# A change to a kernel

A Trainium2 kernel in raw Bass. Each change is traced through the code before it is run; then its result is given, and at the end why.

## The inputs

From the reference program:

~~~python
kernel_name = 'mk_recurrent_d1_jaxref_r8_4ffe1e'
~~~

The reference program's inputs, by name, type and shape:

~~~text
L0_attn_hidden_states: float32 [1, 1024, 512]
L0_attn_q_a_w: float32 [512, 192]
L0_attn_q_a_norm_w: float32 [192]
L0_attn_q_b_w: float32 [192, 6144]
L0_attn_kv_a_w: float32 [512, 128]
L0_attn_kv_a_norm_w: float32 [64]
L0_attn_kv_b_w: float32 [64, 8192]
L0_attn_o_w: float32 [4096, 512]
L0_attn_idx_wq_w: float32 [512, 2048]
L0_attn_idx_wk_w: float32 [512, 128]
L0_attn_idx_weights_w: float32 [512, 16]
L0_ffn_W_base: float32 [512, 512]
L0_ffn_b_base: float32 [512]
L0_ffn_W_router: float32 [8, 512]
L0_ffn_lora_A: float32 [8, 16, 512]
L0_ffn_lora_B: float32 [8, 512, 16]
~~~

## The kernel

This version passes the check below. Parts that the changes do not touch are left out, as marked.

~~~python
from contextlib import ExitStack
# ... lines 2 to 7 stand in the diff
ALU = mybir.AluOpType
ACT = mybir.ActivationFunctionType
AX = mybir.AxisListType.X
P = 128
S, HID = 1024, 512
NT = S // P
GT = 4
GW = GT * P
NG = NT // GT
HC = HID // P
H, NOPE, ROPE, VD = 32, 128, 64, 128
QR, KVR = 192, 64
NP = H // 2
IH, ID, TOPK = 16, 128, 128
# ... lines 22 to 26 left out
IW_SCALE = float(IH) ** -0.5 * float(ID) ** -0.5
# ... lines 28 to 32 left out
ROUNDS = TOPK // 8
SLOTS = 4
TOP_INDEX = {4: 2, 5: 2}
# ... lines 36 to 42 stand in the diff
def extent(t):
    return (t + 1) * P
def acc_at(t):
# ... lines 46 to 71 left out
def rounds(per):
# ... lines 73 to 77 left out
    for n, (t, is_max) in enumerate(ops):
        before = [m for m in range(n) if ops[m] == (t, not is_max)]
        last = [m for m in range(len(ops)) if ops[m] == (t, not is_max)]
# ... lines 81 to 86 left out
def build(nc, A):
    with ExitStack() as ctx:
        def sb(name, shape, dt=F32):
            return ctx.enter_context(nc.sbuf_tensor(name, shape, dt))
# ... lines 91 to 93 left out
            return ctx.enter_context(nc.semaphore(name))
        psS = psum("psS", [P, 2, 1024])
        psT = psum("psT", [P, 2, 512])
# ... lines 97 to 112 stand in the diff
        iw = sb("iw", [P, NT, IH])
# ... lines 114 to 120 stand in the diff
        PTh = sb("PTh", [P, NBUF, 512], F16)
        PTl = sb("PTl", [P, NBUF, 512], F16)
        qAB = sb("qAB", [P, 2, GW])
        cT = ikT[:, 0:GW]
        m1 = ikT[:, GW:2 * GW]
        m2 = sb("m2", [P, GW])
        nmax = sb("nmax", [P, 2 * GT])
        den = sb("den", [P, 2 * GT])
# ... lines 129 to 133 left out
        wkv2 = sb("wkv2", [P, 1])
        def early(lo, n):
            return OT[:, lo:lo + n]
        at = 0
        xin = early(at, NT * HID).rearrange("p (t d) -> p t d", t=NT); at += NT * HID
        pj = early(at, NT * NPROJ).rearrange("p (t n) -> p t n", t=NT); at += NT * NPROJ
        xnT = early(at, HC * S).rearrange("p (c s) -> p c s", c=HC); at += HC * S
        wproj = early(at, HC * NPROJ).rearrange("p (c n) -> p c n", c=HC); at += HC * NPROJ
        ktab = early(at, NT * ROPE).rearrange("p (t a n) -> p t a n", t=NT, a=2); at += NT * ROPE
        wqb = early(at, QR); at += QR
# ... lines 144 to 158 stand in the diff
        WbT = Wc1[:, :].rearrange("p (c n) -> p c n", c=HC)
# ... lines 160 to 165 stand in the diff
            return (g + 1, 0) if g + 1 < NG else None
# ... lines 167 to 176 stand in the diff
        block = ctx.enter_context(nc.Block())
        def W(eng, s, v):
            if isinstance(v, int) and v <= 0:
# ... lines 180 to 182 left out
            eng.sem_inc(s_passed, 1)
        s_x = [sem(f"s_x{t}") for t in range(NT)]
# ... lines 185 to 193 stand in the diff
        def yout(t):
            return Sm[:, t % 2, HID:2 * HID]
        def load_head(sp, slot, h):
            sp.dma_start(hslot[slot][:, 0:QR + 2 * KVR],
                         A["headw"][bass.ds(h, 1)].rearrange("a p n -> p (a n)")).then_inc(s_wd[slot], 16)
            sp.dma_start(oslot[slot], A["o_w"][bass.ds(h * VD, VD), :]).then_inc(s_wd[slot], 16)
# ... lines 200 to 210 stand in the diff
                sp.dma_start(xin[:, t, :], A["x"][t * P:(t + 1) * P, :]).then_inc(s_x[t], 16)
                if t == 0:
                    sp.dma_start(wproj, A["wproj"].rearrange("(c p) n -> p c n", p=P)).then_inc(s_w, 16)
            sp.dma_start(wslot[:, 0, :, :], A["ik_w"].rearrange("(c p) n -> p c n", p=P)).then_inc(s_w2, 16)
# ... lines 215 to 222 stand in the diff
                if g:
                    sp.wait_ge(s_ikc, 2)
# ... lines 225 to 227 left out
                    sp.dma_start(xnT_dram, xnT.rearrange("p c s -> p (c s)")).then_inc(s_spill, 16)
                else:
                    sp.wait_ge(IX[1]["q"], IH)
                    load_index(sp, s, 0, 0)
# ... lines 232 to 237 stand in the diff
                        load_index(sp, s, slot, i * 2 + slot)
            sp.wait_ge(s_spill, 32)
# ... lines 240 to 262 stand in the diff
            sp.wait_ge(AT[1]["exp"], NP * 2 * GT)
            for t in range(NT):
                if t >= 2:
                    sp.wait_ge(s_fadd, t - 1)
                    sp.dma_start(A["out"][(t - 2) * P:(t - 1) * P, :], yout(t)).then_inc((s_fo0, s_fo1)[t % 2], 16)
                sp.dma_start(Sm[:, t % 2, 0:HID], A["x"][t * P:(t + 1) * P, :]).then_inc((s_fd0, s_fd1)[t % 2], 16)
            for t in range(NT - 2, NT):
                sp.wait_ge(s_fadd, t + 1)
                sp.dma_start(A["out"][t * P:(t + 1) * P, :], yout(t)).then_inc((s_fo0, s_fo1)[t % 2], 16)
# ... lines 272 to 274 left out
        def _(pool):
            nc.gpsimd.memset(ident[:, :], 0.0).then_inc(s_init, 1)
            nc.gpsimd.memset(acc[:, :], 0.0).then_inc(s_init, 1)
# ... lines 278 to 282 left out
            nc.gpsimd.affine_select(out=maskb[:, 0:P], in_=maskb[:, 0:P], compare_op=ALU.is_ge, fill=MASKED,
                                    base=0, pattern=[[-1, P]], channel_multiplier=1).then_inc(s_accz, 1)
            for t in range(1, NT):
                d = acc[:, acc_at(t) + t * P:acc_at(t) + (t + 1) * P]
                nc.gpsimd.affine_select(out=d, in_=d, compare_op=ALU.is_ge, fill=FUTURE,
                                        base=0, pattern=[[-1, P]], channel_multiplier=1).then_inc(s_accz, 1)
            G = nc.gpsimd
            np_ = [0]
            def link(ins):
                np_[0] += 1
                ins.then_inc(s_pool, 1)
# ... lines 294 to 300 stand in the diff
            link(G.tensor_tensor(kbuf[:, :, 0:KVR], latn, wk3, ALU.mult))
            link(G.tensor_tensor(kbuf[:, :, 128:192], latn, wk3, ALU.mult))
            link(G.tensor_copy(Vhl[:, :, 0, :], latn))
            link(G.tensor_tensor(Vhl[:, :, 1, :], latn, Vhl[:, :, 0, :], ALU.subtract))
            kp = pj[:, :, CPE:CPE + ROPE].rearrange("p t (i a) -> p t i a", a=2)
            ro = kbuf[:, :, KVR:KVR + ROPE].rearrange("p t (i a) -> p t i a", a=2)
            kt4 = ktmp.rearrange("p t (i a) -> p t i a", a=2)
# ... lines 308 to 312 left out
            link(G.tensor_tensor(ro[:, :, :, 0], ro[:, :, :, 0], kt4[:, :, :, 0], ALU.subtract))
            link(G.tensor_tensor(ro[:, :, :, 1], ro[:, :, :, 1], kt4[:, :, :, 1], ALU.add))
            link(G.tensor_tensor(qn, pj[:, :, 0:QR], rq.unsqueeze(2).broadcast_to([P, NT, QR]), ALU.mult))
            G.tensor_tensor(qn, qn, wqb.unsqueeze(1).broadcast_to([P, NT, QR]), ALU.mult).then_inc(s_kq, 1)
            def before(g, s, p, left):
                if not isinstance(p, int):
                    pool.wait_ge(s["sc"], p * 8 - left)
                elif g:
                    pool.wait_ge(AT[g - 1]["sc"], NP * 8 - left)
            def queries(g, s, cols, p):
                pool.wait_ge(s["m2"], p + 1)
                nc.gpsimd.tensor_tensor(m2[:, :], m2[:, :], ropeS[:, cols], ALU.mult).then_inc(s["rot"], 1)
                pool.wait_ge(s["cps"], p + 1)
                before(g, s, p, 4)
                own(pool)
                nc.gpsimd.tensor_copy(qAB[0:64, 0, :], cT[0:64, :]).then_inc(s["qa"], 1)
                pool.wait_ge(s["m1"], p + 1)
                pool.wait_ge(s["rot"], p + 1)
                nc.gpsimd.tensor_tensor(qAB[64:P, 0, :], m1[64:P, :], m2[64:P, :], ALU.add).then_inc(s["qa"], 1)
                before(g, s, p, 0)
# ... lines 333 to 345 stand in the diff
            n = len(tiles)
            def head(i, slot, first):
                act.wait_ge(s["q"], i * 2 + (slot + 1))
                if not first:
                    act.wait_ge(s["sc"], i * (2 * n) + (slot * n - n))
                nc.scalar.activation(qAB[:, slot, :], psT[:, slot, :], ACT.Copy).then_inc(s["qc"], 1)
                for k, t in enumerate(tiles):
                    idx = i * (2 * n) + (slot * n + k)
                    act.wait_ge(s["sc"], idx + 1)
                    if not (first and slot * n + k < 2):
                        act.wait_ge(s["acc"], idx - 1)
                    b = (slot * n + k) % 2
                    nc.scalar.activation(Sm[:, b, 0:extent(t)], psS[:, b, 0:extent(t)], ACT.Relu).then_inc(s["relu"], 1)
            if g == 0:
                act.wait_ge(IX[1]["acc"], IH * GT)
# ... lines 361 to 366 left out
        def _(act):
            act.wait_ge(s_mv, 1)
            nc.scalar.activation(small[:, 24:32], small[:, 16:24], ACT.Sqrt).then_inc(s_sd, 1)
            for t in range(NT):
                act.wait_ge(s_xt, t + 1)
                nc.scalar.activation(xnT[:, :, t * P:(t + 1) * P], psT[:, t % 2, :].rearrange("p (c n) -> p c n", c=HC),
                                     ACT.Copy).then_inc(s_xc, 1)
                act.wait_ge(s_pj, t + 1)
                nc.scalar.activation(pj[:, t, :], psO[:, t % 2, 0:NPROJ], ACT.Copy).then_inc(s_pjc, 1)
            act.wait_ge(s_sq, 1)
            nc.scalar.activation(small[:, 64:80], small[:, 48:64], ACT.Sqrt).then_inc(s_sd, 1)
            for k in range(2):
                act.wait_ge(s_ik, k + 1)
                nc.scalar.activation(ikT[:, k * 512:(k + 1) * 512], psS[:, 0, k * 512:(k + 1) * 512], ACT.Copy).then_inc(s_ikc, 1)
            act.wait_ge(s_rexp, 1)
            nc.scalar.activation(small[:, 88:152], small[:, 88:152], ACT.Exp).then_inc(s_rexp, 1)
            act_index(act, 1)
            for t in range(NT):
                act.wait_ge(s_kt, t + 1)
# ... lines 386 to 398 stand in the diff
                    nc.scalar.activation(Wc1[:, bass.ds(h * 64, 64)], psT[:, k % 2, 0:64], ACT.Copy).then_inc(s_wcc, 1)
# ... lines 400 to 412 stand in the diff
                chunks = plan(g)
                nch = len(chunks)
                def exp(p, j, first, last_of_prev=False):
                    act.wait_ge(s["masked"], p * 8 + (j + 1))
                    if not (first and j < 2):
                        act.wait_ge(s["pt"], transposed(g, p, j - 2))
                    if not first and j % GT == 0:
                        act.wait_ge(s["onrm"], p * 2 + (j // GT - 1))
# ... lines 421 to 430 stand in the diff
                                exp(p + 1, 0, False)
                        if kind == "c":
                            nxt = following(g, p, last)
                            if nxt:
                                act.wait_ge(AT[nxt[0]]["qp"], nxt[1] * 2 + 1)
                                act.wait_ge(s["qb"], p * 2 + 2)
                                nc.scalar.activation(cT[:, :], psT[:, bank, :], ACT.Copy).then_inc(AT[nxt[0]]["cps"], 1)
                        elif kind == "o" and not first:
                            act.wait_ge(s["otr"], p * 2 + (c - 1))
                            nc.scalar.activation(OT[:, bass.ds((p - 1) * S + (g * GW + c * GW // 2), GW // 2)],
                                                 psT[:, bank, 0:GW // 2], ACT.Copy).then_inc(s["ot"], 1)
                        elif kind == "chunk":
                            nb = chunks[c][5]
                            act.wait_ge(s["pt"], p * nch + (c + 1))
                            if not (first and c < NBUF):
                                act.wait_ge(s["on"], p * nch + (c - NBUF + 1))
                            nc.scalar.activation(PTh[:, c % NBUF, 0:nb * P], psT[:, bank, 0:nb * P], ACT.Copy).then_inc(s["hi"], 1)
                if g:
                    act.wait_ge(AT[0]["onrm"], 2 * NP)
                else:
# ... lines 451 to 459 stand in the diff
                    nc.scalar.activation(OT[:, at:at + GW // 2], psT[:, c, 0:GW // 2], ACT.Copy).then_inc(s["ot"], 1)
            for t in range(NT):
                act.wait_ge(s_gy, t + 1)
                nc.scalar.activation(Pr[:, t % 2, 0:HID], Pr[:, t % 2, HID:2 * HID], ACT.Exp, scale=-1.0).then_inc(s_ge, 1)
        @block.vector
        def _(dve):
            nv = [0]
            V = nc.vector
            def link(ins):
                nv[0] += 1
                ins.then_inc(s_vec, 1)
                dve.wait_ge(s_vec, nv[0])
# ... lines 472 to 548 left out
            for g in (1, 0):
# ... lines 550 to 552 left out
                def accumulate(i, slot, first):
                    head = i * 2 + slot
                    for k, t in enumerate(tiles):
                        idx = i * (2 * n) + (slot * n + k)
                        dve.wait_ge(s["relu"], idx + 1)
                        if not (first and slot == 0):
                            dve.wait_ge(s["acc"], idx - n + 1)
                        a = acc[:, acc_at(t):acc_at(t) + extent(t)]
                        sc = iw[:, t, head:head + 1] if isinstance(head, int) else iw[:, t, bass.ds(head, 1)]
                        V.scalar_tensor_tensor(a, Sm[:, (slot * n + k) % 2, 0:extent(t)], sc, a, ALU.mult, ALU.add).then_inc(s["acc"], 1)
                    if g == 0:
                        half = len(rounds(TOP_INDEX)) // 2
                        for op in range(half * slot, half * slot + half):
# ... lines 566 to 571 stand in the diff
                    accumulate(i, 0, False)
                    accumulate(i, 1, False)
            def rope(g, pe_out):
                own(dve)
                V.stream_shuffle(m2[:, :], pe_out, SWAP).then_inc(AT[g]["m2"], 1)
                V.tensor_tensor(m1[:, :], pe_out, ropeC[:, g * GW:(g + 1) * GW], ALU.mult).then_inc(AT[g]["m1"], 1)
            n = len(rounds(TOP_WEIGHTS))
            dve.wait_ge(IX[0]["acc"], IH * (GT - 1))
# ... lines 580 to 585 stand in the diff
                for op in range(n):
                    top(s_topw, TOP_WEIGHTS, i, op, False)
            dve.wait_ge(s_topw, n * (ROUNDS // 2))
            masks(s_mask0, range(1, LATE))
            dve.wait_ge(s_mask0, LATE - 1)
            for g in range(NG):
                s = AT[g]
# ... lines 593 to 595 left out
                def masked(p, j, first):
                    t = GT * g + j % GT
                    n = extent(t)
                    dve.wait_ge(s["sc"], p * 8 + (j + 1))
                    if not (first and j < 2):
                        dve.wait_ge(s["exp"], p * 8 + (j - 1))
# ... lines 602 to 608 left out
                    V.tensor_copy(osum[:, h, :, :], o[:, :, 1, :]).then_inc(s["ln"], 1)
                    dve.wait_ge(s["ln"], p * 6 + (3 * h + 2))
                    V.tensor_tensor(osum[:, h, :, :], o[:, :, 0, :], osum[:, h, :, :], ALU.add).then_inc(s["ln"], 1)
# ... lines 612 to 617 left out
                def body(p, first, last):
                    for u, (kind, c, j) in enumerate(seq):
                        bank = u % 2
                        if kind == "chunk" and (c == 0 or chunks[c - 1][0] != j):
                            if j < 6:
                                masked(p, j + 2, first)
                            elif not last:
                                masked(p + 1, j - 6, False)
                        if kind == "pe":
                            nxt = following(g, p, last)
                            if nxt:
                                dve.wait_ge(AT[nxt[0]]["qp"], nxt[1] * 2 + 2)
                                dve.wait_ge(s["qb"], p * 2 + 2)
                                rope(nxt[0], psT[:, bank, :])
                        elif kind == "chunk":
                            nb = chunks[c][5]
                            dve.wait_ge(s["hi"], p * nch + (c + 1))
                            V.tensor_tensor(PTl[:, c % NBUF, 0:nb * P], psT[:, bank, 0:nb * P], PTh[:, c % NBUF, 0:nb * P],
                                            ALU.subtract).then_inc(s["lo"], 1)
                            done = c - LAG
                            if done == nch // 2 - 1:
                                norm(p, 0, first)
                            elif done + nch == nch - 1 and not first:
                                norm(p - 1, 1, False)
                            every = 2 * GT // len(rounds(TOP_ATTEND))
                            if g == 0 and j % every == 0 and (c == 0 or chunks[c - 1][0] != j):
                                top(s_topa, TOP_ATTEND, p, j // every, first)
                if g:
# ... lines 646 to 651 stand in the diff
                with dve.Fori(1, NP - 1) as p:
# ... lines 653 to 659 stand in the diff
                        dve.wait_ge(s_ge, t - 1)
                    dve.wait_ge(s_gm, t + 1)
                    V.tensor_tensor(Pr[:, t % 2, HID:2 * HID], psS[:, t % 2, 0:HID], bias, ALU.add).then_inc(s_gy, 1)
                if t:
                    u = t - 1
                    e, y = Pr[:, u % 2, 0:HID], Pr[:, u % 2, HID:2 * HID]
# ... lines 666 to 676 left out
        def _(pe):
            T = nc.tensor
            def bank_read(g, s, seq, nch, p, u, first, last):
                v = u - 2
                nxt = following(g, p, last)
# ... lines 682 to 685 left out
                kind, c, _ = seq[v % len(seq)]
# ... lines 687 to 695 left out
            def mm(out, lhsT, rhs, start=True, stop=True):
                return T.matmul(out, lhsT, rhs, start=start, stop=stop)
            pe.wait_ge(s_ident, 1)
            pe.wait_ge(s_w, 16)
            for t in range(NT + 1):
                if t < NT:
# ... lines 702 to 704 left out
                    for c in range(HC):
                        last = T.transpose(psT[:, t % 2, c * P:(c + 1) * P], xin[:, t, c * P:(c + 1) * P], ident[:, :])
                    last.then_inc(s_xt, 1)
                if t:
                    u = t - 1
                    pe.wait_ge(s_xc, u + 1)
                    if u >= 2:
                        pe.wait_ge(s_pjc, u - 1)
# ... lines 713 to 719 stand in the diff
                last.then_inc(s_ik, 1)
            def keys_and_latents():
                pe.wait_ge(s_kq, 1)
                pe.wait_ge(IX[1]["qc"], IH)
# ... lines 724 to 729 stand in the diff
                    T.transpose(psT[0:QR - P, t % 2, 3 * P:4 * P], qn[:, t, P:QR], ident[:, :]).then_inc(s_kt, 1)
                pe.wait_ge(s_hw, 1)
                for t in range(NT):
                    if t >= 2:
# ... lines 734 to 739 stand in the diff
                s = IX[g]
                tiles = [t for t in range(GT * g, GT * g + GT) if t]
                n = len(tiles)
                def project(i, slot, first):
                    pe.wait_ge(s[f"dma{slot}"], i * 16 + 16)
                    if not first:
                        pe.wait_ge(s["qc"], i * 2 + (slot - 1))
                    for c in range(HC):
                        last = mm(psT[:, slot, :], wslot[:, slot, c, :], xnT[:, c, g * GW:(g + 1) * GW], c == 0, c == HC - 1)
                    last.then_inc(s["q"], 1)
                def score(i, slot, first):
                    pe.wait_ge(s["qc"], i * 2 + (slot + 1))
                    for k, t in enumerate(tiles):
# ... lines 753 to 757 left out
                        for lo in range(0, extent(t), 512):
                            hi = min(lo + 512, extent(t))
                            last = mm(psS[:, b, lo:hi], q, ikT[:, lo:hi])
# ... lines 761 to 772 left out
            pe.wait_ge(IX[0]["relu"], IH * (GT - 1))
            def head_weights(i, k, first):
                dst = hslot[k]
                pe.wait_ge(s_wd[k], i * 32 + 32)
                if not (first and k < 2):
                    pe.wait_ge(s_wcc, i * (2 * SLOTS) + (2 * k - 2))
                wk, wv = dst[:, QR:QR + KVR], dst[:, QR + KVR:QR + 2 * KVR]
                mm(psT[:, k % 2, 0:64], dst[:, 0:P], wk)
                mm(psT[0:QR - P, k % 2, 64:128], dst[:, P:QR], wk).then_inc(s_wm, 1)
                if not first and k % 2 == 0:
                    pe.wait_ge(s_wvc, i * 2 + (k // 2 - 1))
# ... lines 784 to 794 stand in the diff
                for k in range(SLOTS):
                    head_weights(i, k, False)
            pe.wait_ge(s_wcc, 2 * H)
            pe.wait_ge(s_wvc, NP)
            for g in range(NG):
                s = AT[g]
# ... lines 801 to 803 left out
                def score(p, j, first):
                    h, t = j // GT, GT * g + j % GT
                    if j == 0:
                        pe.wait_ge(s["qa"], p * 2 + 2)
                    if j == GT:
                        pe.wait_ge(s["qb"], p * 2 + 2)
# ... lines 810 to 813 left out
                    for lo in range(0, extent(t), 512):
                        hi = min(lo + 512, extent(t))
                        last = mm(psS[:, j % 2, lo:hi], q, keys[:, lo:hi])
                    last.then_inc(s["sc"], 1)
                def latent(p, c, first):
# ... lines 819 to 823 left out
                    for k in range(nb):
# ... lines 825 to 827 left out
                        last = T.matmul(o[:, 0:KVR], PTl[:, c % NBUF, k * P:(k + 1) * P], Vhl[:, b, 0, :],
                                        start=False, stop=False, skip_group_check=True)
                    last.then_inc(s["on"], 1)
                def body(p, first, last):
                    for u, (kind, c, j) in enumerate(seq):
                        bank = u % 2
                        if kind == "chunk" and (c == 0 or chunks[c - 1][0] != j):
                            if j < 6:
                                score(p, j + 2, first)
                            elif not last:
                                score(p + 1, j - 6, False)
                        nxt = following(g, p, last)
                        if kind in ("c", "pe") and not nxt or kind == "o" and first:
                            continue
# ... lines 842 to 848 stand in the diff
                        else:
                            _, h, slot, t, b0, nb, ends = chunks[c]
                            if c == 0 or chunks[c - 1][0] != j:
                                pe.wait_ge(s["exp"], p * 8 + (j + 1))
                            for k in range(nb):
                                m = T.transpose(psT[:, bank, k * P:(k + 1) * P],
                                                Pr[:, j % 2, (b0 + k) * P:(b0 + k + 1) * P], ident[:, :])
                            m.then_inc(s["pt"], 1)
                            if c >= LAG:
                                latent(p, c - LAG, first)
                            elif not first:
                                latent(p - 1, nch + c - LAG, False)
                def outputs(bank, p, half):
                    pe.wait_ge(s["onrm"], p * 2 + 2)
# ... lines 863 to 865 left out
                if g:
                    pe.wait_ge(AT[0]["ot"], 2 * NP)
                else:
                    pe.wait_ge(s["cps"], 1)
                    pe.wait_ge(s["m1"], 1)
                score(0, 0, True)
                score(0, 1, True)
                body(0, True, False)
                with pe.Fori(1, NP - 1) as p:
                    body(p, False, False)
                body(NP - 1, False, True)
                for c in range(nch - LAG, nch):
                    latent(NP - 1, c, False)
                pe.wait_ge(s["lo"], NP * nch)
# ... lines 880 to 886 stand in the diff
                        pe.wait_ge(s_gy, t - 1)
                    else:
                        pe.wait_ge(AT[1]["masked"], NP * 2 * GT)
                    for c in range(HC):
                        mm(psS[:, t % 2, 0:HID], gxnT[:, c, t * P:(t + 1) * P], WbT[:, c, :], c == 0, False)
                    mm(psS[:, t % 2, 0:HID], ghwT[:, t * P:(t + 1) * P], loraB, False, True).then_inc(s_gm, 1)
                if t:
                    u = t - 1
# ... lines 895 to 901 stand in the diff
    import concourse.bacc as bacc
    from concourse.bass_utils import run_bass_kernel_spmd as run
    f = {k.replace("L0_", ""): np.asarray(v) for k, v in inputs.items()}
    x = f["attn_hidden_states"].reshape(S, HID)
    qb = f["attn_q_b_w"].reshape(QR, H, NOPE + ROPE)
    kvb = f["attn_kv_b_w"].reshape(KVR, H, NOPE + VD)
    headw = np.concatenate([qb[:, :, :NOPE].transpose(1, 2, 0), kvb[:, :, :NOPE].transpose(1, 2, 0),
# ... lines 909 to 914 stand in the diff
    ropeC = np.tile(np.repeat(cos.T, 2, axis=0), (2, 1))
    ropeS = np.tile(np.stack([-sin.T, sin.T], axis=1).reshape(ROPE, S), (2, 1))
    arrays = {
        "x": x,
        "wproj": np.concatenate([f["attn_q_a_w"], f["attn_kv_a_w"], f["attn_idx_weights_w"], f["ffn_W_router"].T,
                                 f["ffn_lora_A"].reshape(E * R, HID).T], axis=1),
        "ik_w": f["attn_idx_wk_w"], "iq_w": f["attn_idx_wq_w"],
        "wq_norm": f["attn_q_a_norm_w"], "wkv_norm": f["attn_kv_a_norm_w"],
# ... lines 923 to 936 left out
~~~

## The check

Each version is built for the chip and then run in the instruction-level simulator with its race detector on. The run must end, and the outputs must be finite and agree with the reference within bounds. A version can fail by a data race, a semaphore race, a deadlock, NaN or inf, wrong values, a read of memory that it has not written, or a refusal by the build. The simulator fills memory that was never written with NaN and refuses most reads of bytes that still belong to an earlier tile.

## Change 1, to the kernel above

~~~diff
--- before.py
+++ after.py
@@ -2,6 +2,7 @@
 import concourse.bass as bass
 from concourse import mybir
 F32 = mybir.dt.float32
+F32R = mybir.dt.float32r
 F16 = mybir.dt.float16
 BF16 = mybir.dt.bfloat16
 U32 = mybir.dt.uint32
@@ -36,7 +37,10 @@
 TOP_WEIGHTS = {1: 2, 2: 2, 3: 2}
 TOP_ATTEND = {6: 1, 7: 1}
 LATE = min(TOP_ATTEND)
+SPLIT = 3
 LAG = 2
+WV_FIRST = 4
+WV_LAST = 2
 NBUF = 4
 EXTRA = {0: ("c", 0), 1: ("pe", 0), 3: ("o", 0), 5: ("o", 1)}
 SWAP = [i ^ 1 for i in range(32)]
@@ -97,16 +101,16 @@
         psO = psum("psO", [P, 2, 512])
         OT = sb("OT", [P, NP * S])
         OTv = OT[:, :].rearrange("p (n s) -> p n s", n=NP)
-        Wvo = sb("Wvo", [P, NP * HID])
+        Wvo = sb("Wvo", [P, (NP - WV_FIRST - WV_LAST) * HID])
         Wc1 = sb("Wc1", [P, NP * P])
         low = sb("low", [P, NP * P])
         Wc2 = low[0:QR - P, :]
-        qT2 = low[QR - P:P, 0:S]
-        stage2 = low[QR - P:P, S:S + 2 * P].rearrange("p (a n) -> p a n", a=2)
         KT = sb("KT", [P, S])
         KF = sb("KF", [P, S])
         ikT = sb("ikT", [P, S])
-        qT1 = sb("qT1", [P, S])
+        qh = sb("qh", [P, S], F32R)
+        ql = sb("ql", [P, S], F32R)
+        qr = sb("qr", [P, S], F32R)
         acc = sb("acc", [P, acc_at(NT)])
         maskb = sb("maskb", [P, mask_at(NT)], BF16)
         Vhl = sb("Vhl", [P, NT, 2, KVR], F16)
@@ -114,7 +118,9 @@
         ropeC = sb("ropeC", [P, S])
         ropeS = sb("ropeS", [P, S])
         ident = sb("ident", [P, P])
-        stage1 = sb("stage1", [P, 2, P])
+        stage = sb("stage", [P, 4, P])
+        Wh = sb("Wh", [P, 4, P], F32R)
+        Wl = sb("Wl", [P, 4, P], F32R)
         wslot = sb("wslot", [P, 2, HC, P])
         Sm = sb("Sm", [P, 2, S])
         Pr = sb("Pr", [P, 2, S])
@@ -144,15 +150,16 @@
         wkvb = early(at, KVR); at += KVR
         assert at <= NP * S
         xnT_dram = nc.dram_tensor("xnT_scratch", [P, HC * S], F32, kind="Internal").ap()
+        wvo_dram = nc.dram_tensor("wvo_scratch", [P, WV_FIRST * HID], F32, kind="Internal").ap()
         hwT_dram = nc.dram_tensor("hwT_scratch", [P, S], F32, kind="Internal").ap()
         hwT = Pr[:, 0, :]
-        hwsb = Wvo[:, NT * 704:NT * 832]
+        hwsb = ropeC[:, :]
         hw = hwsb.rearrange("p (t e r) -> p t e r", t=NT, e=E)
         kbuf = Wvo[:, 0:NT * 192].rearrange("p (t n) -> p t n", t=NT)
         qn = Wvo[:, NT * 192:NT * 384].rearrange("p (t n) -> p t n", t=NT)
         latn = Wvo[:, NT * 384:NT * 448].rearrange("p (t n) -> p t n", t=NT)
         tmp = Wvo[:, NT * 448:NT * (448 + 192)].rearrange("p (t n) -> p t n", t=NT)
-        ktmp = Wvo[:, NT * 640:NT * 704].rearrange("p (t n) -> p t n", t=NT)
+        ktmp = ropeS[:, 0:NT * 64].rearrange("p (t n) -> p t n", t=NT)
         hslot = [b[:, 2 * k:2 * k + 2, :].bitcast(F32).rearrange("p a n -> p (a n)") for b in (PTh, PTl) for k in range(2)]
         oslot = [Pr[:, k // 2, (k % 2) * HID:(k % 2) * HID + HID] for k in range(SLOTS)]
         gxnT = acc[:, 0:HC * S].rearrange("p (c s) -> p c s", c=HC)
@@ -160,6 +167,12 @@
         ghwT = low[:, 0:S]
         loraB = low[:, S:S + HID]
         bias = low[:, S + HID:S + 2 * HID]
+        def wvo_of(p):
+            if p < WV_FIRST:
+                return (qh, ql)[p // 2][:, (p % 2) * HID:(p % 2) * HID + HID].bitcast(F32)
+            if p >= NP - WV_LAST:
+                return wslot[:, p - (NP - WV_LAST), :, :].rearrange("p c n -> p (c n)")
+            return Wvo[:, (p - WV_FIRST) * HID:(p - WV_FIRST + 1) * HID]
         def following(g, p, last):
             if not last:
                 return g, p + 1
@@ -167,10 +180,10 @@
         def sems(names):
             return [sem(n) for n in names.split()]
         (s_w, s_w2, s_ident, s_mv, s_sd, s_xn, s_xt, s_xc, s_pj, s_pjc, s_ik, s_ikc, s_kq, s_kt, s_ktc,
-         s_vec, s_rexp, s_sq, s_rms, s_pool, s_iw, s_hw, s_hwt, s_hwc, s_spill, s_accz,
+         s_vec, s_rexp, s_sq, s_rms, s_pool, s_ktl, s_hw, s_hwt, s_hwc, s_spill, s_accz, s_rope, s_wvspill, s_pair, s_whi, s_wlo,
          s_wm, s_wcc, s_wvc, s_init, s_passed) = sems(
             "s_w s_w2 s_ident s_mv s_sd s_xn s_xt s_xc s_pj s_pjc s_ik s_ikc s_kq s_kt s_ktc "
-            "s_vec s_rexp s_sq s_rms s_pool s_iw s_hw s_hwt s_hwc s_spill s_accz "
+            "s_vec s_rexp s_sq s_rms s_pool s_ktl s_hw s_hwt s_hwc s_spill s_accz s_rope s_wvspill s_pair s_whi s_wlo "
             "s_wm s_wcc s_wvc s_init s_passed")
         s_wd = [sem(f"s_wd{k}") for k in range(SLOTS)]
         s_topi, s_topw, s_topa, s_mask0, s_mask1 = sems("s_topi s_topw s_topa s_mask0 s_mask1")
@@ -185,9 +198,9 @@
         IX = [dict(zip("dma0 dma1 q qc sc relu acc".split(),
                        sems(" ".join(f"ix{g}_{n}" for n in "dma0 dma1 q qc sc relu acc".split()))))
               for g in range(NG)]
-        AT = [dict(zip("dma qp qa qb sc masked exp pt cps m1 m2 rot hi lo on onrm otr ot ln".split(),
+        AT = [dict(zip("qp qa qb sc masked exp pt cps m1 m2 rot hi lo on onrm otr ot ln".split(),
                        sems(" ".join(f"at{g}_{n}" for n in
-                                     "dma qp qa qb sc masked exp pt cps m1 m2 rot hi lo on onrm otr ot ln".split()))))
+                                     "qp qa qb sc masked exp pt cps m1 m2 rot hi lo on onrm otr ot ln".split()))))
               for g in range(NG)]
         (s_gload, s_gm, s_gy, s_ge, s_gg, s_gp, s_fin, s_fd0, s_fd1, s_fo0, s_fo1, s_fadd) = sems(
             "s_gload s_gm s_gy s_ge s_gg s_gp s_fin s_fd0 s_fd1 s_fo0 s_fo1 s_fadd")
@@ -200,11 +213,11 @@
         def load_index(sp, s, slot, n):
             sp.dma_start(wslot[:, slot, :, :],
                          A["iq_w"].rearrange("(c p) n -> p c n", p=P)[:, :, bass.ds(n * ID, ID)]).then_inc(s[f"dma{slot}"], 16)
-        def load_pair(sp, s, p):
-            sp.dma_start(stage1[:, 1, :], A["pairw"][bass.ds(p, 1), 0:P].rearrange("a r n -> (a r) n")).then_inc(s["dma"], 16)
-            sp.dma_start(stage2[:, 1, :], A["pairw"][bass.ds(p, 1), P:QR].rearrange("a r n -> (a r) n")).then_inc(s["dma"], 16)
-            sp.dma_start(stage1[:, 0, :], Wc1[:, bass.ds(p * P, P)]).then_inc(s["dma"], 16)
-            sp.dma_start(stage2[:, 0, :], Wc2[:, bass.ds(p * P, P)]).then_inc(s["dma"], 16)
+        def load_pair(sp, p):
+            sp.dma_start(stage[:, 2:4, :], A["pairw"][bass.ds(p, 1)].rearrange("a b r n -> (a r) b n")).then_inc(s_pair, 16)
+            sp.dma_start(stage[:, 0, :], Wc1[:, bass.ds(p * P, P)]).then_inc(s_pair, 16)
+            for half in range(2):
+                sp.dma_start(stage[half * KVR:(half + 1) * KVR, 1, :], Wc2[:, bass.ds(p * P, P)]).then_inc(s_pair, 16)
         @block.sync
         def _(sp):
             for t in range(NT):
@@ -215,8 +228,7 @@
             for dst, src in ((wqb, A["wq_norm"].partition_broadcast(P)), (wkvb, A["wkv_norm"].partition_broadcast(P)),
                              (ktab, A["ktab"].rearrange("(t p) a n -> p t a n", p=P)),
                              (wkv2[0:KVR, :], A["wkv_norm"].rearrange("(n a) -> n a", a=1)),
-                             (wkv2[KVR:P, :], A["wkv_norm"].rearrange("(n a) -> n a", a=1)),
-                             (ropeC[:, :], A["ropeC"]), (ropeS[:, :], A["ropeS"])):
+                             (wkv2[KVR:P, :], A["wkv_norm"].rearrange("(n a) -> n a", a=1))):
                 sp.dma_start(dst, src).then_inc(s_w2, 16)
             for g in (1, 0):
                 s = IX[g]
@@ -232,6 +244,8 @@
                     load_index(sp, s, 1, 1)
                     sp.wait_ge(s_hwc, NT)
                     sp.dma_start(hwT_dram, hwT).then_inc(s_spill, 16)
+                    sp.dma_start(ropeC[:, :], A["ropeC"]).then_inc(s_rope, 16)
+                    sp.dma_start(ropeS[:, :], A["ropeS"]).then_inc(s_rope, 16)
                 with sp.Fori(1, IH // 2) as i:
                     for slot in range(2):
                         sp.wait_ge(s["q"], i * 2 + (slot - 1))
@@ -240,23 +254,18 @@
             for slot in range(SLOTS):
                 load_head(sp, slot, slot)
             sp.wait_ge(s_wcc, 4)
-            load_pair(sp, AT[0], 0)
+            load_pair(sp, 0)
             with sp.Fori(1, H // SLOTS) as i:
                 for slot in range(SLOTS):
                     sp.wait_ge(s_wm, i * (2 * SLOTS) + (2 * slot + 2 - 2 * SLOTS))
                     load_head(sp, slot, i * SLOTS + slot)
             for g in range(NG):
-                s = AT[g]
-                if g:
-                    sp.wait_ge(AT[0]["qp"], 2 * NP)
-                    load_pair(sp, s, 0)
-                else:
-                    sp.wait_ge(s_wcc, 2 * H)
-                with sp.Fori(1, NP) as p:
-                    sp.wait_ge(s["qp"], p * 2)
-                    load_pair(sp, s, p)
+                with sp.Fori(1 - g, NP) as p:
+                    sp.wait_ge(s_wlo, p + g * NP)
+                    load_pair(sp, p)
             sp.wait_ge(AT[1]["qp"], 2 * NP)
-            for dst, src in ((gxnT.rearrange("p c s -> p (c s)"), xnT_dram), (ghwT, hwT_dram), (loraB, A["lora_B"]),
+            for dst, src in ((qh[:, :].bitcast(F32), wvo_dram[:, 0:S]), (ql[:, :].bitcast(F32), wvo_dram[:, S:2 * S]),
+                             (gxnT.rearrange("p c s -> p (c s)"), xnT_dram), (ghwT, hwT_dram), (loraB, A["lora_B"]),
                              (bias, A["b_base"].partition_broadcast(P)),
                              (WbT, A["WbT"].rearrange("(c p) n -> p c n", p=P))):
                 sp.dma_start(dst, src).then_inc(s_gload, 16)
@@ -294,7 +303,7 @@
                 pool.wait_ge(s_pool, np_[0])
             rq, rk = small[:, 64:72], small[:, 72:80]
             pool.wait_ge(s_rms, 1)
-            pool.wait_ge(s_w2, 16 * 8)
+            pool.wait_ge(s_w2, 16 * 6)
             pool.wait_ge(s_pjc, NT)
             link(G.tensor_tensor(latn, pj[:, :, CKV:CKV + KVR], rk.unsqueeze(2).broadcast_to([P, NT, KVR]), ALU.mult))
             wk3 = wkvb.unsqueeze(1).broadcast_to([P, NT, KVR])
@@ -333,13 +342,23 @@
                 own(pool)
                 nc.gpsimd.tensor_copy(qAB[64:P, 1, :], cT[64:P, :]).then_inc(s["qb"], 1)
                 nc.gpsimd.tensor_tensor(qAB[0:64, 1, :], m1[0:64, :], m2[0:64, :], ALU.add).then_inc(s["qb"], 1)
+            def split(n):
+                pool.wait_ge(s_whi, n + 1)
+                nc.gpsimd.tensor_tensor(Wl[:, :, :], stage[:, :, :], Wh[:, :, :].bitcast(F32), ALU.subtract).then_inc(s_wlo, 1)
+            split(0)
+            pool.wait_ge(s_rope, 32)
             pool.wait_ge(IX[0]["sc"], IH * (GT - 1))
             for g in range(NG):
                 s = AT[g]
                 cols = slice(g * GW, (g + 1) * GW)
                 queries(g, s, cols, 0)
-                with pool.Fori(1, NP) as p:
+                pool.wait_ge(s["qb"], 2)
+                split(g * NP + 1)
+                with pool.Fori(1, NP - g) as p:
                     queries(g, s, cols, p)
+                    pool.wait_ge(s["qb"], p * 2 + 2)
+                    split(p + (g * NP + 1))
+            queries(NG - 1, AT[NG - 1], slice((NG - 1) * GW, NG * GW), NP - 1)
         def act_index(act, g):
             s = IX[g]
             tiles = [t for t in range(GT * g, GT * g + GT) if t]
@@ -386,13 +405,13 @@
                 c = slice(t * P, (t + 1) * P)
                 nc.scalar.activation(KT[:, c], psT[:, t % 2, 0:P], ACT.Copy).then_inc(s_ktc, 1)
                 nc.scalar.activation(KF[:, c], psT[:, t % 2, P:2 * P], ACT.Copy).then_inc(s_ktc, 1)
-                nc.scalar.activation(qT1[:, c], psT[:, t % 2, 2 * P:3 * P], ACT.Copy).then_inc(s_ktc, 1)
-                nc.scalar.activation(qT2[:, c], psT[0:QR - P, t % 2, 3 * P:4 * P], ACT.Copy).then_inc(s_ktc, 1)
+                nc.scalar.activation(qh[:, c], psT[:, t % 2, 2 * P:3 * P], ACT.Copy).then_inc(s_ktc, 1)
+                nc.scalar.activation(qr[0:QR - P, c], psT[0:QR - P, t % 2, 3 * P:4 * P], ACT.Copy).then_inc(s_ktc, 1)
             for t in range(NT):
                 act.wait_ge(s_hwt, t + 1)
                 nc.scalar.activation(hwT[:, t * P:(t + 1) * P], psO[:, t % 2, 0:P], ACT.Copy).then_inc(s_hwc, 1)
             act_index(act, 0)
-            def weights_out(i):
+            def weights_out(i, wvo):
                 for k in range(SLOTS):
                     h = i * SLOTS + k
                     act.wait_ge(s_wm, i * (2 * SLOTS) + (2 * k + 1))
@@ -400,13 +419,26 @@
                     nc.scalar.activation(Wc2[:, bass.ds(h * 64, 64)], psT[0:QR - P, k % 2, 64:128], ACT.Copy).then_inc(s_wcc, 1)
                     if k % 2:
                         act.wait_ge(s_wm, i * (2 * SLOTS) + (2 * k + 2))
-                        nc.scalar.activation(Wvo[:, bass.ds((h - 1) * (HID // 2), HID)], psO[:, k // 2, :], ACT.Copy,
+                        nc.scalar.activation(wvo(k // 2), psO[:, k // 2, :], ACT.Copy,
                                              scale=wkv2[:, 0:1]).then_inc(s_wvc, 1)
-            weights_out(0)
+            def split(n):
+                act.wait_ge(s_pair, n * 64 + 64)
+                nc.scalar.activation(Wh[:, :, :], stage[:, :, :], ACT.Copy).then_inc(s_whi, 1)
+            def in_sm(i):
+                return lambda k: Sm[:, i, k * HID:(k + 1) * HID]
+            act.wait_ge(IX[0]["acc"], IH * (GT - 1))
+            weights_out(0, in_sm(0))
+            split(0)
             act.wait_ge(AT[0]["qp"], 1)
             nc.scalar.activation(cT[:, :], psS[:, 0, 0:GW], ACT.Copy).then_inc(AT[0]["cps"], 1)
-            with act.Fori(1, H // SLOTS) as i:
-                weights_out(i)
+            weights_out(1, in_sm(1))
+            act.wait_ge(s_wvc, WV_FIRST)
+            act.dma_start(wvo_dram, Sm[:, :, :].rearrange("p a n -> p (a n)")).then_inc(s_wvspill, 16)
+            with act.Fori(2, H // SLOTS - 1) as i:
+                weights_out(i, lambda k: Wvo[:, bass.ds(i * (2 * HID) + ((k - WV_FIRST) * HID), HID)])
+            weights_out(H // SLOTS - 1, lambda k: wslot[:, k, :, :].rearrange("p c n -> p (c n)"))
+            act.wait_ge(AT[0]["qp"], 2)
+            split(1)
             for g in range(NG):
                 s = AT[g]
                 seq = uses(g)
@@ -421,10 +453,14 @@
                     t = GT * g + j % GT
                     nc.scalar.activation(Pr[:, j % 2, 0:extent(t)], Sm[:, j % 2, 0:extent(t)], ACT.Exp,
                                          bias=nmax[:, j:j + 1], scale=-1.0, accum_out=den[:, j:j + 1]).then_inc(s["exp"], 1)
-                def body(p, first, last):
+                def body(p, first, last, final=False):
                     for u, (kind, c, j) in enumerate(seq):
                         bank = u % 2
                         if kind == "chunk" and (c == 0 or chunks[c - 1][0] != j):
+                            if j == SPLIT and not final:
+                                gn, pn = following(g, p, last)
+                                act.wait_ge(AT[gn]["qp"], pn * 2 + 2)
+                                split(p + (g * NP + 2))
                             if j < 7:
                                 exp(p, j + 1, first)
                             elif not last:
@@ -451,9 +487,11 @@
                     act.wait_ge(s_spill, 32)
                 exp(0, 0, True)
                 body(0, True, False)
-                with act.Fori(1, NP - 1) as p:
+                with act.Fori(1, NP - 1 - g) as p:
                     body(p, False, False)
-                body(NP - 1, False, True)
+                if g:
+                    body(NP - 2, False, False, True)
+                body(NP - 1, False, True, bool(g))
                 for c in range(2):
                     act.wait_ge(s["otr"], 2 * NP - 1 + c)
                     at = (NP - 1) * S + g * GW + c * GW // 2
@@ -566,6 +604,12 @@
                             top(s_topi, TOP_INDEX, i, op, first)
                 if g == 0:
                     dve.wait_ge(IX[1]["acc"], IH * GT)
+                    for t in range(NT):
+                        c = slice(t * P, (t + 1) * P)
+                        dve.wait_ge(s_ktc, 4 * (t + 1))
+                        V.tensor_tensor(ql[:, c], psT[:, t % 2, 2 * P:3 * P], qh[:, c].bitcast(F32), ALU.subtract).then_inc(s_ktl, 1)
+                        V.tensor_tensor(qr[QR - P:P, c], psT[0:QR - P, t % 2, 3 * P:4 * P], qr[0:QR - P, c].bitcast(F32),
+                                        ALU.subtract).then_inc(s_ktl, 1)
                 accumulate(0, 0, True)
                 accumulate(0, 1, True)
                 with dve.Fori(1, IH // 2) as i:
@@ -580,6 +624,7 @@
             dve.wait_ge(s_topi, len(rounds(TOP_INDEX)) * (IH // 2))
             for op in range(n):
                 top(s_topw, TOP_WEIGHTS, 0, op, True)
+            dve.wait_ge(s_rope, 32)
             dve.wait_ge(AT[0]["qp"], 2)
             rope(0, psS[:, 1, 0:GW])
             with dve.Fori(1, ROUNDS // 2) as i:
@@ -646,6 +691,8 @@
                     dve.wait_ge(s_topa, len(rounds(TOP_ATTEND)) * ROUNDS)
                     masks(s_mask1, range(LATE, NT))
                     dve.wait_ge(s_mask1, NT - LATE)
+                else:
+                    dve.wait_ge(s_wvspill, 16)
                 masked(0, 0, True)
                 masked(0, 1, True)
                 body(0, True, False)
@@ -653,7 +700,7 @@
                     body(p, False, False)
                 body(NP - 1, False, True)
                 norm(NP - 1, 1, False)
-            dve.wait_ge(s_gload, 16 * 5)
+            dve.wait_ge(s_gload, 16 * 7)
             for t in range(NT + 1):
                 if t < NT:
                     if t >= 2:
@@ -713,7 +760,7 @@
                     for c in range(HC):
                         last = mm(psO[:, u % 2, 0:NPROJ], xnT[:, c, u * P:(u + 1) * P], wproj[:, c, :], c == 0, c == HC - 1)
                     last.then_inc(s_pj, 1)
-            pe.wait_ge(s_w2, 16 * 8)
+            pe.wait_ge(s_w2, 16 * 6)
             for k in range(2):
                 for c in range(HC):
                     last = mm(psS[:, 0, k * 512:(k + 1) * 512], wslot[:, 0, c, :], xnT[:, c, k * 512:(k + 1) * 512], c == 0, c == HC - 1)
@@ -724,6 +771,7 @@
                 for t in range(NT):
                     if t >= 2:
                         pe.wait_ge(s_ktc, 4 * (t - 1))
+                        pe.wait_ge(s_ktl, 2 * (t - 1))
                     T.transpose(psT[:, t % 2, 0:P], kbuf[:, t, 0:128], ident[:, :])
                     T.transpose(psT[:, t % 2, P:2 * P], kbuf[:, t, 64:192], ident[:, :])
                     T.transpose(psT[:, t % 2, 2 * P:3 * P], qn[:, t, 0:P], ident[:, :])
@@ -734,6 +782,7 @@
                         pe.wait_ge(s_hwc, t - 1)
                     T.transpose(psO[:, t % 2, 0:P], hwsb[:, t * P:(t + 1) * P], ident[:, :]).then_inc(s_hwt, 1)
                 pe.wait_ge(s_ktc, 4 * NT)
+                pe.wait_ge(s_ktl, 2 * NT)
             for g in (1, 0):
                 if g == 0:
                     keys_and_latents()
@@ -784,11 +833,15 @@
                 mm(psO[64 * (k % 2):64 * (k % 2) + 64, k // 2, :], wv, oslot[k]).then_inc(s_wm, 1)
             def queries(g, out, part):
                 cols = slice(g * GW, (g + 1) * GW)
-                mm(out, stage1[:, part, :], qT1[:, cols], True, False)
-                mm(out, stage2[:, part, :], qT2[:, cols], False, True).then_inc(AT[g]["qp"], 1)
+                a, b, half = 2 * part, 2 * part + 1, QR - P
+                mm(out, Wh[:, a, :], qh[:, cols], True, False)
+                mm(out, Wl[:, a, :], qh[:, cols], False, False)
+                mm(out, Wh[:, a, :], ql[:, cols], False, False)
+                mm(out, Wh[:, b, :], qr[:, cols], False, False)
+                mm(out, Wl[0:half, b, :], qr[0:half, cols], False, True).then_inc(AT[g]["qp"], 1)
             for k in range(SLOTS):
                 head_weights(0, k, True)
-            pe.wait_ge(AT[0]["dma"], 64)
+            pe.wait_ge(s_wlo, 1)
             queries(0, psS[:, 0, 0:GW], 0)
             queries(0, psS[:, 1, 0:GW], 1)
             with pe.Fori(1, H // SLOTS) as i:
@@ -842,7 +895,7 @@
                         bank_read(g, s, seq, nch, p, u, first, last)
                         if kind in ("c", "pe"):
                             if kind == "c":
-                                pe.wait_ge(AT[nxt[0]]["dma"], nxt[1] * 64 + 64)
+                                pe.wait_ge(s_wlo, p + (g * NP + 2))
                             queries(nxt[0], psT[:, bank, :], ("c", "pe").index(kind))
                         elif kind == "o":
                             outputs(bank, p - 1, c).then_inc(s["otr"], 1)
@@ -880,7 +933,7 @@
                 for half in range(2):
                     outputs(half, NP - 1, half).then_inc(s["otr"], 1)
             pe.wait_ge(AT[1]["ot"], 2 * NP)
-            pe.wait_ge(s_gload, 16 * 5)
+            pe.wait_ge(s_gload, 16 * 7)
             for t in range(NT + 1):
                 if t < NT:
                     if t >= 2:
@@ -895,7 +948,7 @@
                     if u >= 2:
                         pe.wait_ge(s_fadd, u - 1)
                     for p in range(NP):
-                        last = mm(psO[:, u % 2, :], OTv[:, p, u * P:(u + 1) * P], Wvo[:, p * HID:(p + 1) * HID], p == 0, p == NP - 1)
+                        last = mm(psO[:, u % 2, :], OTv[:, p, u * P:(u + 1) * P], wvo_of(p), p == 0, p == NP - 1)
                     last.then_inc(s_fin, 1)
 def kernel(**inputs):
     import numpy as np
@@ -909,6 +962,7 @@
                             kvb[:, :, NOPE:].transpose(1, 2, 0)], axis=2)
     qpe = qb[:, :, NOPE:].reshape(QR, NP, 2, ROPE)[:, :, ::-1]
     pairw = qpe.reshape(QR, NP, P).transpose(1, 0, 2)
+    pairw = np.stack([pairw[:, :P], np.concatenate([pairw[:, P:], pairw[:, P:]], axis=1)], axis=1)
     inv = (np.float32(1.0) / np.float32(10000.0) ** (np.arange(0, ROPE, 2, dtype=np.float32) / np.float32(ROPE))).astype(np.float32)
     ang = np.arange(S, dtype=np.float32)[:, None] * inv[None, :]
     cos, sin = np.cos(ang).astype(np.float32), np.sin(ang).astype(np.float32)
~~~

### Trace

1. Hunks in order.
 - Constants: F32R, SPLIT=3, WV_FIRST=4, WV_LAST=2.
 - Buffers: `Wvo` shrinks to 10 slots; `qT1`, `qT2`, `stage1`, `stage2` go; `qh`, `ql`, `qr`, `stage`, `Wh`, `Wl` come.
 - Aliases: new `wvo_dram`; `hwsb` moves to `ropeC`, `ktmp` to `ropeS`; new `wvo_of`.
 - Semaphores: `s_iw` and `AT["dma"]` go; `s_ktl`, `s_rope`, `s_wvspill`, `s_pair`, `s_whi`, `s_wlo` come.
 - sync: `load_pair` is rewritten, rope tables load late, pair loads wait on `s_wlo`, `qh`/`ql` are restored at the end.
 - pool: `split` writes `Wl`; loop bounds change.
 - scalar: `qh`/`qr` evacuation, weights go to `Sm`/`Wvo`/`wslot`, a spill DMA, `split` writes `Wh`.
 - vector: `ql` and the low half of `qr`; waits on `s_rope`, `s_wvspill`, `s_gload` 16*7.
 - tensor: five-term `queries`, new waits, `wvo_of`.
 - Host: `pairw` becomes [NP,2,128,128].

2. Space. Bytes per partition from printed shapes: OT 65536, Wvo 20480, Wc1 and low 16384, KT/KF/ikT 12288, qh/ql/qr 12288, acc 17920, maskb 9216 (if only `mask_at` counts tile 0), Vhl 2048, iw 512, rope tables 8192, ident 512, stage/Wh/Wl 6144, wslot 4096, Sm/Pr 16384, PTh/PTl 8192, qAB 4096, m2 2048, nmax/den 64. The sum is 206400. `small` needs at least 608, giving 207008; `osum`, with shape unprinted, may add about 2048. The Trainium skill's SBUF page leaves about 208 KiB, 212992 bytes. The change adds -12288+8192+5120 = 1024. The remaining declarations are left out, so the total is not complete, but the printed part fits.

3. Aliases. `tmp` ends at 8*640 = 5120 columns, and `Wvo` has 10*512 = 5120: exact fit. `hwsb` needs 8*128 = 1024 columns, the width of `ropeC`. `ktmp` needs 512. Could the late rope DMA overwrite live data? sync waits `s_hwc` NT; that follows `s_hwt`, which follows `s_kq`, which follows the pool's linked uses of `ktmp`. The transposes of `hwsb` are complete as well. Readers wait `s_rope` 32 on both vector and pool, and two DMAs give 32. Closed.

4. `s_w2`: `ik_w` plus five loads is 96 = 16*6, matching both printed waits. Waits in omitted vector lines are not visible.

5. Key evacuation. For t=0 PE fills psT bank 0, scalar makes four copies (`s_ktc` 4), then vector waits `4 * (t + 1)` = 4 and reads bank 0 while scalar may read bank 1. Can PE refill bank 0 at t=2 early? It waits `s_ktc` 4 and `s_ktl` 2. At t=7 the vector reaches 16, and PE waits `2 * NT` = 16 before index work reuses psT. Is there a cycle? Vector gets here after `IX[1]["acc"]`; PE needs only `IX[1]["qc"]` and `s_kq`. PE also needs `s_hw` afterwards; vector's next work already depended on PE passing it, so it is signalled earlier. No cycle. The `qr[QR - P:P]` write has one PSUM and one SBUF input, both starting at partition 0, and 64 lanes out at 64.

6. Query algebra. Part 0 uses slots 0,1 (Wc1; Wc2 duplicated in both halves), part 1 slots 2,3 (`pairw` first 128 rows; last 64 duplicated). Terms: Wh·qh + Wl·qh + Wh·ql, then `Wh[:, b]` over [high; low] of the last 64 rows, then Wl on the high half. Only low×low is missing, which is second-order small. Start is set on the first matmul, stop on the fifth. Both operands are F32R, and their producers write F32R tiles. `"a b r n -> (a r) b n"` merges a size-1 dim just as the passing `"a p n -> p (a n)"` in `load_head` does.

7. Pair loads. `load_pair` has 1+1+2 DMAs, 64 per pair, matching `n * 64 + 64`. Counts: n=0; g=0 p=1..15; g=1 p=0..15 gives 16..31, 32 in all. The removed `s_wcc, 2 * H` wait guarded Wc1/Wc2. Can pair 1 load before heads 2,3 are copied? sync first waits `s_wm` up to 7*8+0 = 56; PE's head 27 waited `s_wcc` 48+4 = 52, and 8 suffice. Pair 2 waits `s_wlo` 2, after scalar's split(1), after `weights_out(7)`, whose last `s_wm` waits follow PE's `s_wcc` 60, covering heads up to 29. Pair 15 loads after PE has passed `s_wcc` 64. Ordered throughout.

8. Split counts. Scalar: 0, 1, then g=0 bodies p=0..15 give 2..17; g=1 p=0..13 give 18..31; p=14 and 15 are `final`. Pool: 0, 1, then g=0 p=1..15 give 2..16; g=1: 17, then p=1..14 give 18..31, and a last `queries` for p=15. Both make 32. PE at "c" in body p waits p+16g+2: body 15 of g=0 waits 17, which is split(16), pair (1,0). Right.

9. Overwrites. `stage` n is loaded after `s_wlo` n, when both readers of n-1 are done. `Wh` for n+1 waits `qp` of pair n and a full `s_pair`, which itself followed `s_wlo`. Pool's `Wl` write follows `s_whi`, hence that same `qp`. Four DMAs share `s_pair`, but only the full count is awaited and no next batch starts sooner.

10. Deadlock around j=3. Scalar in body p blocks for `qp` of pair p+1 before exp(4). PE reaches "c" and "pe" at EXTRA 0 and 1, before j=3 whether keyed by tile or chunk, and needs only earlier exps. PE's `s_wlo` p+2 needs pool's split(p+1), after `queries` p, which needs `sc` p*8, issued in body p-1 at j=5; scalar's half was in body p-1. For p=0, split(1) follows `qp` 2, and pool's `qb` 2 has no score dependence. The waits run backwards only.

11. Output weights. `in_sm(0)` and `in_sm(1)` place pairs 0..3 in Sm after `IX[0]["acc"]` 48, the last read by accumulate. Spill waits `s_wvc` 4. Vector waits `s_wvspill` 16 before the first `masked`. i=2 starts at 2048-2048 = 0; i=6, k=1 at 6144-1536 = 4608, end 5120. Pairs 14,15 go to `wslot`, past its last projection. `wvo_of` reads the same places. The restore waits `AT[1]["qp"]` 32, downstream of the spill wait through masked and exp; loads number seven, matching 16*7.

12. Is writing `qh` as F32 by DMA a refusal? It happens after the last F32R read, and the later read is also F32. The Trainium skill does not say whether a builder objects to that mix; no printed line shows an objection.

13. Weighing: no ordering, count or shape fault survives. The riskiest new access is the rewriting of `Wh`/`Wl` under PE, closed by `act.wait_ge(AT[gn]["qp"], pn * 2 + 2)`. What remains is F32R build rules and hidden declarations. The forecast is a pass.

Verdict before the run: it passes the check (chance of passing: 77 in 100).

### Result

The version failed with a data race.

~~~text
RaceCondition: Single-core race (core 0)
WRITE(qAB) without proper synchronization with prior op READ(qAB) which is PE instruction #4457, but this WRITE is only synchronized with PE instructions through #4455.
Prior Instruction I-4092 :  PE Matmult out=[dt.float32@psS_set+1536:[[2048, 128], [1, 512]]] in=[dt.float32@KT_set+512:[[1024, 128], [1, 512]], dt.float32@qAB_set+384:[[1024, 128], [1, 128]]] start_tensor_calc=True stop_tensor_calc=True tile_size=(128, 128) tile_position=(0, 0)  update:S[at1_sc]++1
Current Instruction I-474 :  PL TensorCopy out=[dt.float32@qAB_set:[[1024, 64], [1, 512]]] in=[dt.float32@ikT_set:[[1024, 64], [1, 512]]]  update:S[at1_qa]++1
~~~

## Trying a fix

The Pool copy into `qAB[0:64, 0, :]`, which raises `at1_qa`, races with PE #4457. That matmul reads qAB from column 384 and KT from 512 into psS at 1536: head slot 0, j=3, t=7, second column block. The write is ordered only through #4455. The change stops group 1's loop at `NP - g` and peels `queries(NG - 1, ..., NP - 1)`. Its p is the Python int 15, so `before` takes `elif g` and waits on `AT[0]["sc"]` for 124 or 128, long reached, instead of `AT[1]["sc"]` for 116 or 120. Pair 14's scores are unguarded. The repair must supply both counts. Changing `before` covers slot 0 and the same slip at slot 1; p=0 keeps the previous group's wait.

~~~diff
--- before.py
+++ after.py
@@ -325,5 +325,5 @@
             G.tensor_tensor(qn, qn, wqb.unsqueeze(1).broadcast_to([P, NT, QR]), ALU.mult).then_inc(s_kq, 1)
             def before(g, s, p, left):
-                if not isinstance(p, int):
+                if not isinstance(p, int) or p > 0:
                     pool.wait_ge(s["sc"], p * 8 - left)
                 elif g:
~~~

The peeled call now waits for 15*8-4 = 116 and then 120 scores of group 1, as the loop would at p=15. PE issues the 120th in body 14 at j=5, before `score(15, 0)` needs `qa`, so no cycle arises. Calls at p=0 are unchanged, and so are space and semaphore counts. A later fault in the final loads or the F32 view of `qh`, or wrong values, could still be hidden; that risk is modest. Chance of passing: 88 in 100.

The patched version passed the check.

The run confirms that `before` was the fault and that nothing it hid stops this check; the patched version was not run on a chip. The patch cures the race: p=15 gets the same wait as a loop trip, with no extra order. It gives up no overlap that was safe and keeps the whole change. The other peeled call, p=0, needs no mending.

## Why change 1 failed

Before a slot of `qAB` is overwritten for pair p, the score matmuls of pair p-1 in the same group that read that slot must be done. Before the change p=15 was a loop register, so `if not isinstance(p, int)` chose that wait; the integer branch served p=0 alone.

A chip is exposed too: the Trainium skill's architecture page says engines run independently and unsynchronised access to one memory is a real hazard. Damage on a chip: not run.

The trace in hindsight. Step 8 met the place, "a last `queries` for p=15", and used it only to count splits. It never put 15 through `before`. Step 10 then wrote that `queries` p "needs `sc` p*8", which holds for the loop trips but not for the peeled call.

The assumption was that the peeled body keeps the loop's waits. Printed code showed otherwise: `before` branches on the type of p.

Step 13 accordingly named `Wh`/`Wl` as the riskiest access, and its finding that no ordering fault survives was false. `qAB` appears by name only in step 2's byte count; no step checked when it is overwritten. The recounted figures in steps 7, 8 and 11 hold. Step 12's open question about F32R ended in no refusal, and the patched version passed with those lines as they were.

To carry over. When a trip is peeled off a device loop, run its now constant index through each helper that branches on the index's type or value, such as one that tests `isinstance(p, int)`, and compare every wait with the one the loop trip made.
